# A change to a kernel

A Trainium2 kernel in raw Bass. Each change is traced through the code before it is run; then its result is given, and at the end why.

## The inputs

The reference program's inputs, by name, type and shape:

~~~text
x: float32 [64, 128, 256]
ctx_1024: float32 [64, 128, 256]
g_xattn: float32 [2]
g_ffn: float32 [2]
L0_ffn_w1: float32 [1024, 256]
L0_ffn_conv_w: float32 [1024, 1, 3]
L0_ffn_conv_b: float32 [1024]
L0_ffn_w2: float32 [256, 1024]
L1_xattn_Wq: float32 [256, 256]
L1_xattn_Wk: float32 [256, 256]
L1_xattn_Wv: float32 [256, 256]
L1_ffn_gate_weight: float32 [8, 256]
L1_ffn_e_score_correction_bias: float32 [8]
L1_ffn_gate_proj: float32 [8, 128, 256]
L1_ffn_up_proj: float32 [8, 128, 256]
L1_ffn_down_proj: float32 [8, 256, 128]
~~~

## The kernel

This version passes the check below. Parts that the changes do not touch are left out, as marked.

~~~python
from contextlib import ExitStack
import concourse.bass as bass
from concourse import mybir
F32 = mybir.dt.float32
F16 = mybir.dt.float16
ALU = mybir.AluOpType
ACT = mybir.ActivationFunctionType
AX = mybir.AxisListType
P = 128
TILES = 64
D = 256
DC = D // P
HEADS = 16
DH = D // HEADS
SLOT = 4 * DH
VW = 2 * DH
# ... lines 17 to 19 left out
UNROLL = 8
HID = 1024
HC = HID // P
GT = 4
GROUPS = TILES // GT
# ... lines 25 to 28 left out
WS = 32.0
XS = 64.0
LN_EPS = 1e-5
MAGIC = 12582912.0
def reach(engine, semaphore, value):
    if isinstance(value, int) and value <= 0:
        return
    engine.wait_ge(semaphore, value)
def run_steps(engine, step, period, head, count, tail):
    for i in range(head):
        step(i, i % period)
    with engine.Fori(head // period, count // period) as j:
        for u in range(period):
            step(j * period + u, u)
    for i in range(count, count + tail):
        step(i, i % period)
def head_of(g, k):
    return 8 * (g // 2) + 2 * k + g % 2, g % 2
def inside(t, count):
# ... lines 48 to 78 stand in the diff
            pool.wait_ge(const_made, 1)
            nc.gpsimd.affine_select(out=m.ident32[:, :], in_=m.ident32[:, :], pattern=[[-1, P]], compare_op=ALU.is_equal,
                                    fill=0.0, base=0, channel_multiplier=1).then_inc(const_made, 1)
            pool.wait_ge(const_made, 2)
# ... lines 83 to 100 stand in the diff
            def _(sp):
# ... lines 102 to 126 stand in the diff
        hi = ctx.enter_context(nc.sbuf_tensor("proj_hi", [P, 3, DC, D], F16))
        lo = ctx.enter_context(nc.sbuf_tensor("proj_lo", [P, 3, DC, D], F16))
        loaded, hi_ok, lo_ok, turned, copied = (sem(f"proj_{n}") for n in ("loaded", "hi_ok", "lo_ok", "turned", "copied"))
        def start_loads(sp):
            for n, name in enumerate(("L1_xattn_Wq", "L1_xattn_Wk", "L1_xattn_Wv")):
                sp.dma_start(raw[:, n, :, :], io[name].rearrange("(c p) d -> p c d", p=P)).then_inc(loaded, 16)
        deviation_stage(nc, m, sem, "deviation", start_loads)
        block = ctx.enter_context(nc.Block())
        @block.vector
        def _(dve):
            dve.wait_ge(loaded, 48)
            dve.wait_ge(hi_ok, 1)
            nc.vector.scalar_tensor_tensor(out=lo[:], in0=raw[:], scalar=WS, in1=hi[:], op0=ALU.mult, op1=ALU.subtract).then_inc(lo_ok, 1)
            for n in range(4):
                dve.wait_ge(turned, n + 1)
                dst = (w_hi, w_lo)[n // 2][:, n % 2, :]
                nc.vector.tensor_copy(dst, psum[n % 2][:, 0:6 * P]).then_inc(copied, 1)
            dve.wait_ge(copied, 4)
        @block.scalar
        def _(act):
            act.wait_ge(loaded, 48)
            nc.scalar.activation(hi[:], raw[:], ACT.Copy, scale=WS).then_inc(hi_ok, 1)
        @block.gpsimd
        def _(pool):
            make_spread(pool)
        @block.tensor
        def _(pe):
            for n in range(4):
                pe.wait_ge((hi_ok, lo_ok)[n // 2], 1)
                reach(pe, copied, n - 1)
                src = (hi, lo)[n // 2]
                for k in range(6):
                    last = nc.tensor.transpose(psum[n % 2][:, k * P:(k + 1) * P],
                                               src[:, k // 2, k % 2, (n % 2) * P:(n % 2 + 1) * P], m.ident16[:, :])
                last.then_inc(turned, 1)
def recycle(nc, held):
    nc.clear_and_free_semaphores(held)
    with nc.Block() as block:
        @block.sync
        def _(sp):
            sp.nop()
def attention_stage(nc, io, m, layer, sem_scope):
    L = layer
    scale = WS if layer else 1.0
    TL, SL, EL, VL = (n + L for n in (1, 2, 3, 4))
    FL, last_lag = VL + 1, VL + 2
    head = UNROLL * (-(-last_lag // UNROLL))
    with ExitStack() as ctx:
        held = []
        ctx.callback(recycle, nc, held)
        def sem(name):
            held.append(nc.alloc_semaphore(f"a{layer}_{name}"))
            return held[-1]
        def sb(name, shape, dt):
            return ctx.enter_context(nc.sbuf_tensor(f"a{layer}_{name}", shape, dt))
        def bank(name, dt=F32):
            return ctx.enter_context(nc.psum_tensor(f"a{layer}_{name}", [P, 2048 // (4 if dt == F32 else 2)], dt))
        turn = [bank("turn0", F16), bank("turn1", F16)]
        spread = sb("spread", [P, PAIRS, P], F16)
        spread_made = sem("spread_made")
        def make_spread(pool):
            nc.gpsimd.memset(spread[:], scale * scale).then_inc(spread_made, 1)
            pool.wait_ge(spread_made, 1)
            nc.gpsimd.affine_select(out=spread[:], in_=spread[:], pattern=[[-1, PAIRS], [0, P]],
                                    compare_op=ALU.is_equal, fill=0.0, base=0, channel_multiplier=1).then_inc(spread_made, 1)
            pool.wait_ge(spread_made, 2)
            nc.gpsimd.affine_select(out=spread[:], in_=spread[:], pattern=[[-1, PAIRS], [0, P]],
                                    compare_op=ALU.not_equal, fill=scale * scale, base=-SLOT, channel_multiplier=1).then_inc(spread_made, 1)
            pool.wait_ge(spread_made, 3)
# ... lines 196 to 203 stand in the diff
        if layer:
            q_ps, kv_ps, out_t = bank("q_ps"), bank("kv_ps"), out
        else:
            out_t = bank("out_t")
        KR, VR = 2, (4 if layer else UNROLL)
        q_stack = sb("q_stack", [P, 2, HEADS, 4, DH], F16)
        k_stack = sb("k_stack", [P, KR, HEADS, 4, DH], F16)
        q_turned = sb("q_turned", [P, 4, HEADS // 2, P], F16)
        k_turned = sb("k_turned", [P, 4, HEADS // 2, P], F16)
        normed = sb("normed", [P, 2, D], F32)
        v_pad = sb("v_pad", [P, VR, HEADS, VW], F32)
# ... lines 215 to 217 left out
        neg_max = sb("neg_max", [P, 2, 2, SLOT], F16)
        neg_max_t = sb("neg_max_t", [P, 2, P], F16)
        rsum = sb("rsum", [P, HEADS], F32)
        mixed = sb("mixed", [P, 2, D], F32)
        gate = sb("gate", [P, 1], F32)
        if layer:
            split = sb("split", [P, 2, 4, D], F16)
            split_t = sb("split_t", [P, 2, 4 * DC, P], F16)
        made, nf_ok, qh_ok, ql_ok, kh_ok, kl_ok = (sem(n) for n in ("made", "nf_ok", "qh_ok", "ql_ok", "kh_ok", "kl_ok"))
        q_turn, k_turn, m_turn = sem("q_turn"), sem("k_turn"), sem("m_turn")
        q_copied, k_copied, m_copied = sem("q_copied"), sem("k_copied"), sem("m_copied")
        scores_ok, max_ok, neg_ok = sem("scores_ok"), sem("max_ok"), sem("neg_ok")
        scores_t_ok, exp_ok, v_ok = sem("scores_t_ok"), sem("exp_ok"), sem("v_ok")
        values_ok, evicted, out_ok, rsum_ok, out_read, fin_ok = (sem(n) for n in (
            "values_ok", "evicted", "out_ok", "rsum_ok", "out_read", "fin_ok"))
# ... lines 233 to 254 stand in the diff
                def _(sp):
                    sp.wait_ge(cl_ok, 3 * EXPERTS)
                    load_experts(nc, sp, io, m)
            heads = lambda ap: ap.rearrange("p (h d) -> p h d", h=HEADS)
            twice = lambda ap: ap.rearrange("p (h a d) -> p h a d", h=HEADS, a=1).broadcast_to([P, HEADS, 2, DH])
            block_of = lambda g: 2 * (g % 2) + g // 2
            @block.tensor
            def _(pe):
                def turn_maxima(t, u):
                    reach(pe, neg_ok, t + 1)
                    nc.tensor.transpose(score[-1][:, :].bitcast(F16)[:, 0:P], neg_max[:, u % 2, :, :].rearrange("p r n -> p (r n)"),
# ... lines 266 to 291 left out
                def do_values(t, u, g):
                    reach(pe, exp_ok, t * NG + (g + 1))
                    if g == 0:
                        reach(pe, v_ok, t + 1)
                        if layer:
# ... lines 297 to 299 left out
                    for k in range(HG):
                        h, _ = head_of(g, k)
                        last = nc.tensor.matmul(out_t[VW * k:VW * (k + 1), block_of(g) * P:(block_of(g) + 1) * P], v_pad[:, u % VR, h, :],
# ... lines 303 to 305 left out
                def turn_out(t):
                    reach(pe, evicted, t + 1)
                    if not layer:
# ... lines 309 to 317 left out
                def turn_q(i, t, u):
                    reach(pe, ql_ok, t + 1)
                    if layer and inside(i - 1, TILES):
# ... lines 321 to 323 left out
                    turn_stack(turn[0], q_stack[:, u % 2, :, :, :], q_turn)
# ... lines 325 to 376 left out
            def _(dve):
# ... lines 378 to 382 left out
                def step(i, u):
                    run_front, run_project = inside(i, TILES), layer and inside(i - 1, TILES)
                    run_turn, run_scores, run_exps, run_fin = (inside(i - lag, TILES) for lag in (TL, SL, EL, FL))
                    uT, uS, uE, uF = ((u - lag) % UNROLL for lag in (TL, SL, EL, FL))
# ... lines 387 to 389 left out
                    if run_front:
                        if layer:
# ... lines 392 to 396 left out
                        nc.vector.tensor_scalar(normed[:, u % 2, :], m.x[:, i, :], m.mean[:, bass.ds(i, 1)], m.rstd[:, bass.ds(i, 1)],
                                                ALU.subtract, ALU.mult).then_inc(nf_ok, 1)
# ... lines 399 to 401 left out
                    if layer and inside(i - 2, TILES):
                        reach(dve, kh_ok, i - 1)
                        nc.vector.scalar_tensor_tensor(out=k_stack[:, (u - 2) % 2, :, 1, :], in0=heads(kv_ps[:, 0:D]), scalar=0.0,
                                                       in1=k_stack[:, (u - 2) % 2, :, 0, :], op0=ALU.max, op1=ALU.subtract).then_inc(kl_ok, 1)
                        reach(dve, values_ok, i - 5)
                        nc.vector.tensor_scalar(v_pad[:, (u - 2) % VR, :, 0:DH], heads(kv_ps[:, D:2 * D]), 0.0, gate[:, 0:1],
                                                ALU.max, ALU.mult).then_inc(v_ok, 1)
                    if run_project:
                        reach(dve, qh_ok, i)
                        nc.vector.scalar_tensor_tensor(out=q_stack[:, (u - 1) % 2, :, 2, :], in0=heads(q_ps[:, 0:D]), scalar=0.0,
                                                       in1=q_stack[:, (u - 1) % 2, :, 0, :], op0=ALU.max, op1=ALU.subtract).then_inc(ql_ok, 1)
                    if run_scores:
                        take_max(i - SL, 1)
                    if run_fin:
# ... lines 416 to 418 left out
                        nc.vector.reciprocal(rsum[:, :], sums[:, :, DH]).then_inc(rsum_ok, 1)
# ... lines 420 to 422 left out
                    if run_fin:
                        reach(dve, rsum_ok, t + 1)
                        reach(dve, fin_ok, t - 1)
                        nc.vector.tensor_tensor(mixed[:, uF % 2, :].rearrange("p (n r d) -> p r n d", r=2, d=DH),
                                                out[:, :].rearrange("p (r n d) -> p r n d", r=2, d=VW)[:, :, :, 0:DH],
                                                rsum[:, :].rearrange("p (r n) -> p r n", r=2)[:, :, :, None].broadcast_to([P, 2, PAIRS, DH]),
                                                ALU.mult).then_inc(out_read, 1)
                    if run_scores:
                        take_max(i - SL, 2)
                    if run_scores:
                        take_max(i - SL, 3)
                        reach(dve, max_ok, (i - SL) * NG + NG)
                        nc.vector.tensor_scalar(neg_max[:, uS % 2, :, 0:PAIRS].rearrange("p r (a k) -> p r a k", k=HG),
                                                maxes[:, :].rearrange("p (a r k) -> p r a k", r=2, k=HG), -1.0 / (scale * scale), None,
                                                ALU.mult).then_inc(neg_ok, 1)
                    if layer and run_front:
                        reach(dve, s_turn, i + 1)
                        nc.vector.tensor_copy(split_t[:, u % 2, :, :], turn[0][:, :].rearrange("p (n k) -> p n k", k=P)).then_inc(s_copied, 1)
                    if inside(i - last_lag, TILES):
                        t = i - last_lag
                        reach(dve, fin_ok, t + 1)
                        nc.vector.bn_stats(m.stats[:, t, :], m.x[:, t, :])
                run_steps(dve, step, UNROLL, head, TILES, last_lag)
            @block.scalar
            def _(act):
                nc.scalar.preload_act_table(ACT.Exp)
                def do_exp(t, u, g):
                    reach(act, scores_t_ok, t * NG + (g + 1))
                    if g == 0:
                        reach(act, values_ok, t - 1)
                    nc.scalar.activation(exp32[:, u % 2, g, :], score_t[g % 2][:, :], ACT.Exp, scale=DH ** -0.5 / (scale * scale)).then_inc(exp_ok, 1)
# ... lines 454 to 461 stand in the diff
                            reach(act, s_turn, i - 1)
                            nc.scalar.activation(split[:, u % 2, 1, :], m.ctx[:, i, :], ACT.Copy).then_inc(ch_ok, 1)
                        else:
                            reach(act, k_turn, i - 1)
                            nc.scalar.activation(k_stack[:, u % KR, :, 0:3:2, :], twice(m.ctx[:, i, :]), ACT.Copy).then_inc(kh_ok, 1)
                    if layer and inside(i - 1, TILES):
                        reach(act, q_proj, i)
                        reach(act, k_turn, i - 2)
                        nc.scalar.activation(q_stack[:, (u - 1) % 2, :, 0:2, :], twice(q_ps[:, 0:D]), ACT.Relu).then_inc(qh_ok, 1)
                    if run_exps:
                        do_exp(i - EL, uE, 0)
                    if inside(i, TILES):
                        reach(act, nf_ok, i + 1)
                        if layer:
                            nc.scalar.activation(split[:, u % 2, 0, :], normed[:, u % 2, :], ACT.Copy).then_inc(nh_ok, 1)
                        else:
                            reach(act, q_turn, i - 1)
                            nc.scalar.activation(q_stack[:, u % 2, :, 0:2, :], twice(normed[:, u % 2, :]), ACT.Copy).then_inc(qh_ok, 1)
                    if run_exps:
                        do_exp(i - EL, uE, 1)
                    if inside(i - TL, TILES):
# ... lines 483 to 486 left out
                    if layer and inside(i - 1, TILES):
                        reach(act, kv_proj, i)
                        nc.scalar.activation(k_stack[:, (u - 1) % 2, :, 0:3:2, :], twice(kv_ps[:, 0:D]), ACT.Relu).then_inc(kh_ok, 1)
                    if run_exps:
                        do_exp(i - EL, uE, 3)
                    if inside(i - VL, TILES):
# ... lines 493 to 496 left out
                run_steps(act, step, UNROLL, head, TILES, last_lag)
            @block.gpsimd
            def _(pool):
                def step(i, u):
                    if inside(i, TILES):
                        if layer:
                            reach(pool, ch_ok, i + 1)
                            nc.gpsimd.tensor_tensor(split[:, u % 2, 3, :], m.ctx[:, i, :], split[:, u % 2, 1, :],
                                                    ALU.subtract).then_inc(cl_ok, 1)
                        else:
                            reach(pool, kh_ok, i + 1)
                            nc.gpsimd.tensor_tensor(k_stack[:, u % KR, :, 1, :], heads(m.ctx[:, i, :]), k_stack[:, u % KR, :, 0, :],
                                                    ALU.subtract).then_inc(kl_ok, 1)
                            nc.gpsimd.tensor_tensor(v_pad[:, u % VR, :, 0:DH], heads(m.ctx[:, i, :]),
                                                    gate[:, 0:1, None].broadcast_to([P, HEADS, DH]), ALU.mult).then_inc(v_ok, 1)
                            reach(pool, qh_ok, i + 1)
                            nc.gpsimd.tensor_tensor(q_stack[:, u % 2, :, 2, :], heads(normed[:, u % 2, :]), q_stack[:, u % 2, :, 0, :],
                                                    ALU.subtract).then_inc(ql_ok, 1)
                    if layer and inside(i, TILES):
                        reach(pool, nh_ok, i + 1)
                        nc.gpsimd.tensor_tensor(split[:, u % 2, 2, :], normed[:, u % 2, :], split[:, u % 2, 0, :],
                                                ALU.subtract).then_inc(nl_ok, 1)
                    if inside(i - FL, TILES):
                        t = i - FL
                        reach(pool, out_read, t + 1)
                        nc.gpsimd.tensor_tensor(m.x[:, t, :], m.x[:, t, :], mixed[:, (u - FL) % 2, :], ALU.add).then_inc(fin_ok, 1)
                run_steps(pool, step, UNROLL, head, TILES, last_lag)
def bitnet_stage(nc, io, m):
    lag, head = 3, 4
    with ExitStack() as ctx:
        def sem(name):
            return ctx.enter_context(nc.semaphore(f"b_{name}"))
        def sb(name, shape, dt=F32):
            return ctx.enter_context(nc.sbuf_tensor(f"b_{name}", shape, dt))
        def bank(name, dt=F32):
            return ctx.enter_context(nc.psum_tensor(f"b_{name}", [P, 2048 // (4 if dt == F32 else 2)], dt))
# ... lines 533 to 543 left out
        with ExitStack() as prep:
            raw = [prep.enter_context(nc.sbuf_tensor(f"b_raw{n}", [P, 2048], F32)) for n in range(2)]
# ... lines 546 to 551 left out
            def start_loads(sp):
                sp.dma_start(raw[0][:].rearrange("p (c d) -> p c d", c=HC), io["L0_ffn_w1"].rearrange("(c p) d -> p c d", p=P)).then_inc(w1_in, 16)
                sp.dma_start(raw[1][:].rearrange("p (c d) -> p c d", c=DC), io["L0_ffn_w2"].rearrange("(c p) d -> p c d", p=P)).then_inc(w_in, 16)
                with nc.allow_non_contiguous_dma(reason="small"):
                    sp.dma_start(taps[:], io["L0_ffn_conv_w"].rearrange("(c p) a k -> p c (a k)", p=P)).then_inc(taps_in, 16)
                    sp.dma_start(conv_b[:], io["L0_ffn_conv_b"].rearrange("(c p) -> p c", p=P)).then_inc(taps_in, 16)
            deviation_stage(nc, m, sem, "deviation", start_loads)
            block = prep.enter_context(nc.Block())
            @block.tensor
            def _(pe):
                pe.wait_ge(rows_ok, 2)
                nc.tensor.matmul(peaks[:, 0:2], m.ones32[:, :], rows[:, :], start=True, stop=True).then_inc(total_ok, 1)
                pe.wait_ge(chain, 13)
                for n in range(4):
                    reach(pe, copied, n - 1)
                    for k in range(8):
                        q = (n % 2) * 8 + k
                        a, b = (q % HC, q // HC) if n < 2 else (q % DC, q // DC)
                        width = D if n < 2 else HID
                        last = nc.tensor.transpose(turn[n % 2][:, k * P:(k + 1) * P],
                                                   tern[n // 2][:, a * width + b * P:a * width + (b + 1) * P], m.ident16[:, :])
                    last.then_inc(turned, 1)
            @block.vector
            def _(dve):
# ... lines 576 to 581 left out
                nc.vector.tensor_reduce(rows[:, 0:1], raw[0][:], AX.X, ALU.add, apply_absolute_value=True).then_inc(rows_ok, 1)
                dve.wait_ge(w_in, 16)
                nc.vector.tensor_reduce(rows[:, 1:2], raw[1][:], AX.X, ALU.add, apply_absolute_value=True).then_inc(rows_ok, 1)
# ... lines 585 to 621 left out
        with nc.Block() as block:
            @block.tensor
            def _(pe):
# ... lines 625 to 674 left out
            def _(dve):
                def convolve(t, u, c):
                    reach(dve, tap_l, t * HC + (c + 1))
                    dst = hidden[:, u % 2, c, :].rearrange("p (t k) -> p t k", k=P)[:, :, 0:P - 1]
                    nc.vector.scalar_tensor_tensor(out=dst, in0=hid[c % 2][:, :].rearrange("p (t k) -> p t k", k=P)[:, :, 1:P],
                                                   scalar=taps[:, c, 2:3], in1=dst, op0=ALU.mult, op1=ALU.add).then_inc(tap_r, 1)
# ... lines 681 to 689 left out
                def rescale(t, u, c):
                    if c == POOL_CHUNKS:
                        reach(dve, scales_ok, t + 1)
                    nc.vector.tensor_tensor(hidden[:, u % 2, c, :], hidden[:, u % 2, c, :], scales[:, :], ALU.mult).then_inc(mult_ok, 1)
                def round_hidden(t, u, n):
# ... lines 695 to 701 left out
                    nc.vector.tensor_scalar(ints[:, c, :], hidden[:, u % 2, c, :], MAGIC, MAGIC, ALU.add, ALU.subtract).then_inc(ints_ok, 1)
                def token_scales(t, u):
# ... lines 704 to 708 left out
                    nc.vector.reciprocal(scale_mid[:], peak_mid[:]).then_inc(mid_ok, 1)
                    nc.vector.tensor_scalar(back_mid[:, u % 2, :], peak_mid[:], out_back[:, 0:1], None, ALU.mult)
                    reach(dve, mid_ok, t * 4 + 3)
                    nc.vector.tensor_scalar(scale_mid[:], scale_mid[:], 127.0, None, ALU.mult).then_inc(mid_ok, 1)
# ... lines 713 to 716 left out
                def quantise(j, part):
# ... lines 718 to 726 left out
                    if part == 2:
# ... lines 728 to 730 left out
                        nc.vector.reciprocal(scale_in[:], peak_in[:]).then_inc(in_ok, 1)
                        nc.vector.tensor_scalar(back_in[:], peak_in[:], in_back[:, 0:1], None, ALU.mult)
                        reach(dve, in_ok, j * 4 + 3)
                        nc.vector.tensor_scalar(scale_in[:], scale_in[:], 127.0, None, ALU.mult).then_inc(in_ok, 1)
# ... lines 735 to 744 left out
                def step(j, u):
                    for c in range(HC + 2):
# ... lines 747 to 770 left out
                        if c == 7 and inside(j, GROUPS):
                            reach(dve, hi_ok, j + 1)
                            nc.vector.tensor_tensor(x_parts[:, 1, :, :], normed[:], x_parts[:, 0, :, :], ALU.subtract).then_inc(lo_ok, 1)
# ... lines 774 to 777 left out
            def _(act):
# ... lines 779 to 783 left out
                def step(j, u):
                    for c in range(HC + 3):
                        if c < HC and inside(j - 1, GROUPS):
# ... lines 787 to 793 left out
                            nc.scalar.activation(shifted[:, c % 2, :], hid[c % 2][:, :], ACT.Copy, scale=taps[:, c, 0:1]).then_inc(tap_l, 1)
# ... lines 795 to 811 left out
            def _(pool):
                def step(j, u):
                    for c in range(HC):
                        if inside(j - 1, GROUPS):
                            n = (j - 1) * HC + c
                            reach(pool, tap_l, n + 1)
                            reach(pool, tap_r, n + 1)
                            dst = hidden[:, (u - 1) % 2, c, :].rearrange("p (t k) -> p t k", k=P)[:, :, 1:P]
                            nc.gpsimd.tensor_tensor(dst, dst, shifted[:, c % 2, :].rearrange("p (t k) -> p t k", k=P)[:, :, 0:P - 1],
                                                    ALU.add).then_inc(conv_ok, 1)
                        if 4 <= c < 4 + POOL_CHUNKS and inside(j - 2, GROUPS):
                            if c == 4:
                                reach(pool, scales_ok, j - 1)
                            nc.gpsimd.tensor_tensor(hidden[:, (u - 2) % 2, c - 4, :], hidden[:, (u - 2) % 2, c - 4, :], scales[:, :],
                                                    ALU.mult).then_inc(pool_mult, 1)
                run_steps(pool, step, 2, head, GROUPS, lag)
def load_experts(nc, sp, io, m):
# ... lines 829 to 835 left out
    for c in range(DC):
        sp.dma_start(m.expert_raw[2][:, :, c * P:(c + 1) * P], down[c]).then_inc(m.expert_loaded[2], 16)
    for n, count in enumerate((16, 16, 32, 48)):
        sp.wait_ge(m.expert_loaded[n], count)
def expert_stage(nc, io, m):
    lag, head = 2, 2
    with ExitStack() as ctx:
        def sem(name):
            return ctx.enter_context(nc.semaphore(f"e_{name}"))
        def sb(name, shape, dt=F32):
            return ctx.enter_context(nc.sbuf_tensor(f"e_{name}", shape, dt))
        def bank(name, dt=F32):
            return ctx.enter_context(nc.psum_tensor(f"e_{name}", [P, 2048 // (4 if dt == F32 else 2)], dt))
# ... lines 849 to 851 left out
        wt = {name: sb(f"{name}_t", [P, 2, DC, EXPERTS * P], F16) for name in ("gate", "up")}
# ... lines 853 to 859 left out
        with ExitStack() as prep:
            raw, raw_r, loaded = m.expert_raw, m.router_raw, m.expert_loaded
# ... lines 862 to 872 left out
            def _(pool):
                nc.gpsimd.memset(select[:], 1.0 / (WS * WS)).then_inc(const_ok, 1)
                nc.gpsimd.memset(before4[:], 1.0).then_inc(const_ok, 1)
                nc.gpsimd.memset(before8[:], 1.0).then_inc(const_ok, 1)
                pool.wait_ge(const_ok, 3)
                nc.gpsimd.affine_select(out=before4[:], in_=before4[:], pattern=[[1, EGROUPS], [-1, EGROUPS]], compare_op=ALU.is_gt,
                                        fill=0.0, base=0, channel_multiplier=0).then_inc(const_ok, 1)
                nc.gpsimd.affine_select(out=before8[:], in_=before8[:], pattern=[[1, EXPERTS], [-1, EXPERTS]], compare_op=ALU.is_gt,
                                        fill=0.0, base=0, channel_multiplier=0).then_inc(const_ok, 1)
                nc.gpsimd.affine_select(out=select[:], in_=select[:], pattern=[[-1, EXPERTS], [0, P]], compare_op=ALU.is_equal,
                                        fill=0.0, base=0, channel_multiplier=1).then_inc(const_ok, 1)
                pool.wait_ge(const_ok, 6)
                nc.gpsimd.affine_select(out=select[:], in_=select[:], pattern=[[-1, EXPERTS], [0, P]], compare_op=ALU.not_equal,
                                        fill=1.0 / (WS * WS), base=-EXPERTS, channel_multiplier=1).then_inc(const_ok, 1)
                pool.wait_ge(const_ok, 7)
            @block.scalar
            def _(act):
                for n in range(4):
                    if n < 3:
                        act.wait_ge(loaded[n], 16 if n < 2 else 32)
                        nc.scalar.activation(hi[n][:], raw[n], ACT.Copy, scale=WS).then_inc(hi_made, 1)
                    for c in range(DC if n else 0):
                        act.wait_ge(hi_turned, 2 * (n - 1) + c + 1)
                        dst, blocks = turned_to(n - 1, 0, c)
                        nc.scalar.activation(dst, blocks(turn[c][:, :]), ACT.Copy).then_inc(hi_copied, 1)
                act.wait_ge(hi_copied, 6)
            @block.vector
            def _(dve):
                for n in range(4):
                    if n < 3:
                        dve.wait_ge(loaded[n], 16 if n < 2 else 32)
                        dve.wait_ge(hi_made, n + 1)
                        nc.vector.scalar_tensor_tensor(out=lo[n][:], in0=raw[n], scalar=WS, in1=hi[n][:],
                                                       op0=ALU.mult, op1=ALU.subtract).then_inc(lo_made, 1)
                    for c in range(DC if n else 0):
                        dve.wait_ge(lo_turned, 2 * (n - 1) + c + 1)
                        dst, blocks = turned_to(n - 1, 1, c)
                        nc.vector.tensor_copy(dst, blocks(turn_lo[c])).then_inc(lo_copied, 1)
                    if n == 0:
                        dve.wait_ge(loaded[3], 48)
                        nc.vector.tensor_copy(router[:, 0, :, :], raw_r[:]).then_inc(route_ok, 1)
                        dve.wait_ge(route_ok, 1)
                        nc.vector.tensor_tensor(router[:, 1, :, :], raw_r[:], router[:, 0, :, :], ALU.subtract).then_inc(route_ok, 1)
                        nc.vector.tensor_scalar(res_gate[:], m.tanh_gates[:, 3:4], 1.0 / WS, None, ALU.mult).then_inc(route_ok, 1)
                dve.wait_ge(lo_copied, 6)
                dve.wait_ge(route_ok, 3)
            @block.tensor
            def _(pe):
                for n in range(3):
                    for part, (made, turned, copied, dst, src) in enumerate((
                            (hi_made, hi_turned, hi_copied, turn, hi), (lo_made, lo_turned, lo_copied, turn_lo, lo))):
                        pe.wait_ge(made, n + 1)
                        for c in range(DC):
                            reach(pe, copied, 2 * n + c - 1)
                            for e in range(EXPERTS):
                                last = nc.tensor.transpose(dst[c][:, e * P:(e + 1) * P], src[n][:, e, c * P:(c + 1) * P], m.ident16[:, :])
                            last.then_inc(turned, 1)
# ... lines 930 to 951 left out
        with nc.Block() as block:
            @block.sync
            def _(sp):
                view = io["out"].rearrange("b s d -> s b d")
                def step(j, u):
                    if inside(j - 2, GROUPS):
                        t = j - 2
                        reach(sp, fin_ok, t + 1)
                        sp.dma_start(view[:, (t * GT):(t * GT) + GT, :] if isinstance(t, int) else view[:, bass.ds(t * GT, GT), :],
                                     m.x[:, (t * GT):(t * GT) + GT, :] if isinstance(t, int) else m.x[:, bass.ds(t * GT, GT), :]).then_inc(stored, 16)
                run_steps(sp, step, 2, head, GROUPS, lag)
                sp.wait_ge(stored, 16 * GROUPS)
            @block.tensor
            def _(pe):
# ... lines 966 to 1010 left out
                def step(j, u):
                    for e in range(EXPERTS):
                        if inside(j - 1, GROUPS):
# ... lines 1014 to 1017 left out
                            product(gate_ps, wt["gate"], u - 1, e).then_inc(gate_ok, 1)
# ... lines 1019 to 1037 left out
            def _(dve):
                nc.vector.memset(w_turned[:], 0.0).then_inc(w_zero, 1)
                dve.wait_ge(w_zero, 1)
                def expert(t, u, e):
# ... lines 1042 to 1044 left out
                    nc.vector.tensor_tensor(act1[:, p, :], sig[:, p, :], gate_ps[:, :], ALU.mult).then_inc(act1_ok, 1)
                    reach(dve, up_ok, n + 1)
                    reach(dve, act1_ok, n + 1)
                    nc.vector.tensor_tensor(act2[:, p, :], act1[:, p, :], up_ps[:, :], ALU.mult).then_inc(act2_ok, 1)
# ... lines 1049 to 1051 left out
                    nc.vector.tensor_tensor(act3[:, p, :], act2[:, p, :], weight_ps[:, :], ALU.mult).then_inc(act3_ok, 1)
                def route(j, piece):
# ... lines 1054 to 1058 left out
                    def ranks(values, count, above, equal, before, rank):
                        theirs = values[:, :, None, :].broadcast_to([P, GT, count, count])
                        own = values[:, :, :, None].broadcast_to([P, GT, count, count])
                        first = before[:, None, :, :].broadcast_to([P, GT, count, count])
# ... lines 1063 to 1079 left out
                    if piece == 2:
# ... lines 1081 to 1087 left out
                        nc.vector.tensor_tensor(w_parts[:, :, 1, :], weight[:], w_parts[:, :, 0, :], ALU.subtract).then_inc(w_ok, 1)
                        assert step[0] == CH
                w_ok_hi = sem("w_ok_hi")
                def step(j, u):
# ... lines 1092 to 1097 left out
                    for e in range(EXPERTS):
                        if inside(j - 1, GROUPS):
                            expert(j - 1, u - 1, e)
                        if e == 0 and inside(j - 2, GROUPS):
                            t = j - 2
                            reach(dve, down_ok, t * EXPERTS + EXPERTS)
                            for k in range(GT):
                                x = m.x[:, t * GT + k, :]
                                last = nc.vector.scalar_tensor_tensor(out=x, in0=out[k // 2][:, (k % 2) * D:(k % 2 + 1) * D],
                                                                      scalar=res_gate[:, 0:1], in1=x, op0=ALU.mult, op1=ALU.add)
# ... lines 1108 to 1118 left out
                run_steps(dve, step, 2, head, GROUPS, lag)
            @block.scalar
            def _(act):
                nc.scalar.preload_act_table(ACT.Sigmoid)
                def step(j, u):
                    if inside(j, GROUPS):
                        reach(act, norm_ok, j + 1)
                        reach(act, t_turn, 2 * j)
                        nc.scalar.activation(n_parts[:, 0, :, :], normed[:], ACT.Copy).then_inc(hi_ok, 1)
                    for e in range(EXPERTS):
                        if inside(j - 1, GROUPS):
                            n = (j - 1) * EXPERTS + e
                            reach(act, gate_ok, n + 1)
                            reach(act, act1_ok, n - 1)
                            nc.scalar.activation(sig[:, e % 2, :], gate_ps[:, :], ACT.Sigmoid, scale=1.0 / WS).then_inc(sig_ok, 1)
                        if inside(j - 1, GROUPS):
                            reach(act, act3_ok, n + 1)
                            reach(act, down_ok, n - 1)
                            nc.scalar.activation(a_parts[:, e % 2, 0, :], act3[:, e % 2, :], ACT.Copy).then_inc(ahi_ok, 1)
                        if e == 2 and inside(j, GROUPS):
                            reach(act, logits_ok, j + 1)
                            reach(act, w_ok, j)
                            nc.scalar.activation(score[:].rearrange("p t e -> p (t e)"), route_ps[:, 0:GT * EXPERTS], ACT.Sigmoid).then_inc(score_ok, 1)
                run_steps(act, step, 2, head, GROUPS, lag)
            @block.gpsimd
            def _(pool):
                def step(j, u):
                    if inside(j, GROUPS):
                        reach(pool, hi_ok, j + 1)
                        nc.gpsimd.tensor_tensor(n_parts[:, 1, :, :], normed[:], n_parts[:, 0, :, :], ALU.subtract).then_inc(lo_ok, 1)
                    for e in range(EXPERTS):
                        if inside(j - 1, GROUPS):
                            reach(pool, ahi_ok, (j - 1) * EXPERTS + (e + 1))
                            nc.gpsimd.tensor_tensor(a_parts[:, e % 2, 1, :], act3[:, e % 2, :], a_parts[:, e % 2, 0, :],
                                                    ALU.subtract).then_inc(alo_ok, 1)
                run_steps(pool, step, 2, head, GROUPS, lag)
def build_program(nc, io):
    with ExitStack() as ctx:
        m = Shared()
        def sb(name, shape, dt=F32):
            return ctx.enter_context(nc.sbuf_tensor(name, shape, dt))
        def sem(name):
            return ctx.enter_context(nc.semaphore(name))
        m.x = sb("x", [P, TILES, D])
        m.gates, m.tanh_gates = sb("gates", [P, 4]), sb("tanh_gates", [P, 4])
        m.ident32, m.ident16 = sb("ident32", [P, P]), sb("ident16", [P, P], F16)
        m.ones32 = sb("ones32", [P, P])
        m.stats = sb("stats", [P, TILES, 6])
        m.mean2 = sb("mean", [P, TILES])
        m.root = sb("root", [P, TILES])
        m.rstd2 = sb("rstd", [P, TILES])
        m.rstd, m.mean = m.rstd2[:, :], m.mean2[:, :]
        m.router_raw, m.router_bias = sb("router_raw", [P, DC, EXPERTS]), sb("router_bias", [P, EXPERTS])
# ... lines 1172 to 1178 stand in the diff
        m.rstd, m.mean = m.rstd2[:, :], m.mean2[:, :]
        attention_stage(nc, io, m, 1, sem)
        deviation_stage(nc, m, sem, "dev3")
        m.rstd, m.mean = (v[:, :].rearrange("p (j k) -> p j k", k=GT) for v in (m.rstd2, m.mean2))
        expert_stage(nc, io, m)
_INS = ["x", "ctx_1024", "g_xattn", "g_ffn", "L0_ffn_w1", "L0_ffn_conv_w", "L0_ffn_conv_b", "L0_ffn_w2",
        "L1_xattn_Wq", "L1_xattn_Wk", "L1_xattn_Wv", "L1_ffn_gate_weight", "L1_ffn_e_score_correction_bias",
        "L1_ffn_gate_proj", "L1_ffn_up_proj", "L1_ffn_down_proj"]
def kernel(**inputs):
    import numpy as np
# ... lines 1189 to 1192 left out
    arrays, io = {}, {}
    for name in _INS:
        a = np.ascontiguousarray(inputs[name])
        arrays[f"in_{name}"] = a
        io[name] = nc.dram_tensor(f"in_{name}", a.shape, mb.dt.from_np(a.dtype), kind="ExternalInput").ap()
    io["out"] = nc.dram_tensor("out", (TILES, P, D), mb.dt.float32, kind="ExternalOutput").ap()
    build_program(nc, io)
    result = run_bass_kernel_spmd(nc, [arrays], core_ids=[0])
    return result.results[0]["out"]
~~~

## The check

Each version is built for the chip and then run in the instruction-level simulator with its race detector on. The run must end, and the outputs must be finite and agree with the reference within bounds. A version can fail by a data race, a semaphore race, a deadlock, NaN or inf, wrong values, a read of memory that it has not written, or a refusal by the build. The simulator fills memory that was never written with NaN and refuses most reads of bytes that still belong to an earlier tile.

## Change 1, to the kernel above

~~~diff
--- before.py
+++ after.py
@@ -48,31 +48,38 @@
     return not isinstance(t, int) or 0 <= t < count
 class Shared:
     pass
-def load_stage(nc, io, m, sem):
-    chunks = 4
-    per = TILES // chunks
-    x_in = [sem(f"x_loaded{c}") for c in range(chunks)]
-    ctx_in = m.ctx_in = [sem(f"ctx_loaded{c}") for c in range(chunks)]
-    gates_in = sem("gates_loaded")
-    const_made = sem("constants_made")
-    tanh_made = sem("tanh_made")
+X_CUTS = (0, 16, 32, 48, 60, TILES)
+CTX_CUTS = (0, UNROLL, 32, TILES)
+def start_stage(nc, io, m, sem, fill_constants, make_spread):
+    x_in = [sem(f"x_loaded{c}") for c in range(len(X_CUTS) - 1)]
+    m.ctx_in = [sem(f"ctx_loaded{c}") for c in range(len(CTX_CUTS) - 1)]
+    gates_in, tanh_made, const_made = sem("gates_loaded"), sem("tanh_made"), sem("constants_made")
+    steps = deviation_signals(sem, "first")
     x_view = io["x"].rearrange("b s d -> s b d")
     ctx_view = io["ctx_1024"].rearrange("b s d -> s b d")
     with nc.Block() as block:
         @block.sync
         def _(sp):
-            for c in range(chunks):
-                sp.dma_start(m.x[:, c * per:(c + 1) * per, :], x_view[:, c * per:(c + 1) * per, :]).then_inc(x_in[c], 16)
-            for c in range(chunks):
-                sp.dma_start(m.ctx[:, c * per:(c + 1) * per, :], ctx_view[:, c * per:(c + 1) * per, :]).then_inc(ctx_in[c], 16)
-            sp.wait_ge(ctx_in[0], 16)
+            def load_x(c):
+                a, b = X_CUTS[c:c + 2]
+                sp.dma_start(m.x[:, a:b, :], x_view[:, a:b, :]).then_inc(x_in[c], 16)
+            def load_ctx(c):
+                a, b = CTX_CUTS[c:c + 2]
+                sp.dma_start(m.ctx[:, a:b, :], ctx_view[:, a:b, :]).then_inc(m.ctx_in[c], 16)
+            for c in range(len(x_in) - 1):
+                load_x(c)
+            load_ctx(0)
+            load_x(len(x_in) - 1)
+            for c in range(1, len(m.ctx_in)):
+                load_ctx(c)
         @block.scalar
         def _(act):
             act.dma_start(m.gates[:, 0:2], io["g_xattn"].rearrange("(a n) -> a n", a=1).broadcast_to([P, 2])).then_inc(gates_in, 16)
             act.dma_start(m.gates[:, 2:4], io["g_ffn"].rearrange("(a n) -> a n", a=1).broadcast_to([P, 2])).then_inc(gates_in, 16)
             act.wait_ge(gates_in, 32)
             nc.scalar.activation(m.tanh_gates[:, :], m.gates[:, :], ACT.Tanh).then_inc(tanh_made, 1)
-            act.wait_ge(tanh_made, 1)
+            nc.scalar.preload_act_table(ACT.Sqrt)
+            deviation_root(nc, act, m, steps)
         @block.gpsimd
         def _(pool):
             nc.gpsimd.memset(m.ident32[:, :], 1.0).then_inc(const_made, 1)
@@ -83,18 +90,40 @@
             nc.gpsimd.tensor_copy(m.ident16[:, :], m.ident32[:, :]).then_inc(const_made, 1)
             nc.gpsimd.memset(m.ones32[:, :], 1.0).then_inc(const_made, 1)
             pool.wait_ge(const_made, 4)
+            make_spread(pool)
         @block.vector
         def _(dve):
-            for c in range(chunks):
+            fill_constants(dve, tanh_made)
+            for c in range(len(x_in)):
                 dve.wait_ge(x_in[c], 16)
-                with dve.Fori(c * per // UNROLL, (c + 1) * per // UNROLL) as j:
-                    for u in range(UNROLL):
-                        nc.vector.bn_stats(m.stats[:, j * UNROLL + u, :], m.x[:, j * UNROLL + u, :])
+                for t in range(X_CUTS[c], X_CUTS[c + 1]):
+                    last = nc.vector.bn_stats(m.stats[:, t, :], m.x[:, t, :])
+            deviation_chain(nc, dve, m, steps)
+def deviation_signals(sem, name):
+    steps = Shared()
+    steps.joined, steps.biased, steps.rooted, steps.inverted = (sem(f"{name}_{n}") for n in ("joined", "biased", "rooted", "inverted"))
+    return steps
+def deviation_chain(nc, dve, m, steps):
+    even_mean, even_dev, odd_mean, odd_dev = (m.stats[:, :, k] for k in (1, 2, 4, 5))
+    nc.vector.tensor_tensor(m.mean2[:, :], even_mean, odd_mean, ALU.add).then_inc(steps.joined, 1)
+    nc.vector.tensor_tensor(m.root[:, :], even_mean, odd_mean, ALU.subtract).then_inc(steps.joined, 1)
+    nc.vector.tensor_tensor(m.rstd2[:, :], even_dev, odd_dev, ALU.add).then_inc(steps.joined, 1)
+    dve.wait_ge(steps.joined, 3)
+    nc.vector.tensor_scalar(m.mean2[:, :], m.mean2[:, :], 0.5, None, ALU.mult).then_inc(steps.joined, 1)
+    nc.vector.scalar_tensor_tensor(out=m.root[:, :], in0=m.root[:, :], scalar=D / 4.0, in1=m.root[:, :],
+                                   op0=ALU.mult, op1=ALU.mult).then_inc(steps.joined, 1)
+    dve.wait_ge(steps.joined, 5)
+    nc.vector.tensor_tensor(m.rstd2[:, :], m.rstd2[:, :], m.root[:, :], ALU.add).then_inc(steps.joined, 1)
+    dve.wait_ge(steps.joined, 6)
+    nc.vector.tensor_scalar(m.rstd2[:, :], m.rstd2[:, :], 1.0 / D, LN_EPS, ALU.mult, ALU.add).then_inc(steps.biased, 1)
+    dve.wait_ge(steps.rooted, 1)
+    nc.vector.reciprocal(m.rstd2[:, :], m.root[:, :]).then_inc(steps.inverted, 1)
+    dve.wait_ge(steps.inverted, 1)
+def deviation_root(nc, act, m, steps):
+    act.wait_ge(steps.biased, 1)
+    nc.scalar.activation(m.root[:, :], m.rstd2[:, :], ACT.Sqrt).then_inc(steps.rooted, 1)
 def deviation_stage(nc, m, sem, name, start_loads=None):
-    joined = sem(f"{name}_joined")
-    biased = sem(f"{name}_biased")
-    rooted = sem(f"{name}_rooted")
-    inverted = sem(f"{name}_inverted")
+    steps = deviation_signals(sem, name)
     with nc.Block() as block:
         if start_loads is not None:
             @block.sync
@@ -102,25 +131,10 @@
                 start_loads(sp)
         @block.vector
         def _(dve):
-            even_mean, even_dev, odd_mean, odd_dev = (m.stats[:, :, k] for k in (1, 2, 4, 5))
-            nc.vector.tensor_tensor(m.mean2[:, :], even_mean, odd_mean, ALU.add).then_inc(joined, 1)
-            nc.vector.tensor_tensor(m.root[:, :], even_mean, odd_mean, ALU.subtract).then_inc(joined, 1)
-            nc.vector.tensor_tensor(m.rstd2[:, :], even_dev, odd_dev, ALU.add).then_inc(joined, 1)
-            dve.wait_ge(joined, 3)
-            nc.vector.tensor_scalar(m.mean2[:, :], m.mean2[:, :], 0.5, None, ALU.mult).then_inc(joined, 1)
-            nc.vector.scalar_tensor_tensor(out=m.root[:, :], in0=m.root[:, :], scalar=D / 4.0, in1=m.root[:, :],
-                                           op0=ALU.mult, op1=ALU.mult).then_inc(joined, 1)
-            dve.wait_ge(joined, 5)
-            nc.vector.tensor_tensor(m.rstd2[:, :], m.rstd2[:, :], m.root[:, :], ALU.add).then_inc(joined, 1)
-            dve.wait_ge(joined, 6)
-            nc.vector.tensor_scalar(m.rstd2[:, :], m.rstd2[:, :], 1.0 / D, LN_EPS, ALU.mult, ALU.add).then_inc(biased, 1)
-            dve.wait_ge(rooted, 1)
-            nc.vector.reciprocal(m.rstd2[:, :], m.root[:, :]).then_inc(inverted, 1)
-            dve.wait_ge(inverted, 1)
+            deviation_chain(nc, dve, m, steps)
         @block.scalar
         def _(act):
-            act.wait_ge(biased, 1)
-            nc.scalar.activation(m.root[:, :], m.rstd2[:, :], ACT.Sqrt).then_inc(rooted, 1)
+            deviation_root(nc, act, m, steps)
 def projection_weights(nc, io, m, w_hi, w_lo, psum, make_spread, sem):
     with ExitStack() as ctx:
         raw = ctx.enter_context(nc.sbuf_tensor("proj_raw", [P, 3, DC, D], F32))
@@ -196,8 +210,6 @@
         if layer:
             w_hi, w_lo = sb("w_hi", [P, DC, 3 * D], F16), sb("w_lo", [P, DC, 3 * D], F16)
             projection_weights(nc, io, m, w_hi, w_lo, turn, make_spread, sem)
-        else:
-            deviation_stage(nc, m, sem, "deviation")
         score = [bank(f"score{n}") for n in range(1 if layer else 2)]
         score_t = [bank("score_t0"), bank("score_t1")]
         out = bank("out")
@@ -233,22 +245,25 @@
         if layer:
             nh_ok, nl_ok, ch_ok, cl_ok = sem("nh_ok"), sem("nl_ok"), sem("ch_ok"), sem("cl_ok")
             s_turn, s_copied, q_proj, kv_proj = sem("s_turn"), sem("s_copied"), sem("q_proj"), sem("kv_proj")
-        with nc.Block() as block:
-            @block.vector
-            def _(dve):
-                nc.vector.memset(q_stack[:, :, :, 3, :], 0.0).then_inc(made, 1)
-                nc.vector.memset(neg_max[:], 0.0).then_inc(made, 1)
-                nc.vector.memset(k_stack[:, :, :, 3, :], 0.0).then_inc(made, 1)
-                nc.vector.memset(v_pad[:], 0.0).then_inc(made, 1)
-                dve.wait_ge(made, 4)
-                nc.vector.memset(k_stack[:, :, :, 3, 0:1], 1.0).then_inc(made, 1)
-                nc.vector.memset(v_pad[:, :, :, DH:DH + 1], 1.0).then_inc(made, 1)
-                nc.vector.tensor_scalar(gate[:], m.tanh_gates[:, layer:layer + 1], 1.0 / scale, None, ALU.mult).then_inc(made, 1)
-                dve.wait_ge(made, 7)
-            if not layer:
-                @block.gpsimd
-                def _(pool):
-                    make_spread(pool)
+        def fill_constants(dve, tanh_made=None):
+            nc.vector.memset(q_stack[:, :, :, 3, :], 0.0).then_inc(made, 1)
+            nc.vector.memset(neg_max[:], 0.0).then_inc(made, 1)
+            nc.vector.memset(k_stack[:, :, :, 3, :], 0.0).then_inc(made, 1)
+            nc.vector.memset(v_pad[:], 0.0).then_inc(made, 1)
+            dve.wait_ge(made, 4)
+            nc.vector.memset(k_stack[:, :, :, 3, 0:1], 1.0).then_inc(made, 1)
+            nc.vector.memset(v_pad[:, :, :, DH:DH + 1], 1.0).then_inc(made, 1)
+            if tanh_made is not None:
+                dve.wait_ge(tanh_made, 1)
+            nc.vector.tensor_scalar(gate[:], m.tanh_gates[:, layer:layer + 1], 1.0 / scale, None, ALU.mult).then_inc(made, 1)
+            dve.wait_ge(made, 7)
+        if layer:
+            with nc.Block() as block:
+                @block.vector
+                def _(dve):
+                    fill_constants(dve)
+        else:
+            start_stage(nc, io, m, sem_scope, fill_constants, make_spread)
         with nc.Block() as block:
             if layer:
                 @block.sync
@@ -454,8 +469,8 @@
                 def step(i, u):
                     run_exps = inside(i - EL, TILES)
                     uE = (u - EL) % UNROLL
-                    if not layer and isinstance(i, int) and i == head - 1:
-                        for loaded in m.ctx_in[1:]:
+                    if not layer and isinstance(i, int) and i in (0, head - 1):
+                        for loaded in m.ctx_in[1:] if i else m.ctx_in[:1]:
                             act.wait_ge(loaded, 16)
                     if inside(i, TILES):
                         if layer:
@@ -1172,7 +1187,6 @@
         m.ctx = sb("ctx", [P, TILES, D])
         m.expert_raw = [m.ctx[:, n * EXPERTS:(n + 1) * EXPERTS, :] for n in range(3)]
         m.expert_loaded = [sem(f"expert_loaded{n}") for n in range(4)]
-        load_stage(nc, io, m, sem)
         attention_stage(nc, io, m, 0, sem)
         m.rstd, m.mean = (v[:, :].rearrange("p (j k) -> p j k", k=GT) for v in (m.rstd2, m.mean2))
         bitnet_stage(nc, io, m)
~~~

### Trace

1. The diff, hunk by hunk.
 - `load_stage` becomes `start_stage`. There are five x chunks (0,16,32,48,60,64) and three ctx chunks (0,8,32,64), and the wait of SP on `ctx_in[0]` is gone. ACT drops its wait on `tanh_made`, preloads Sqrt and runs `deviation_root`. Pool appends `make_spread`. DVE runs `fill_constants`, 64 unrolled `bn_stats`, then `deviation_chain`.
 - `deviation_stage` is factored into signals, chain and root, with the same instructions. The buffers are `m.stats`, `m.mean2`, `m.root` and `m.rstd2`.
 - The attention stage of layer 0 no longer calls `deviation_stage`.
 - The constants block becomes `fill_constants`. Layer 1 runs it alone in a block, and layer 0 passes it to `start_stage`.
 - ACT waits for `m.ctx_in[:1]` at i = 0 and for `[1:]` at i = head - 1.
 - `build_program` drops the `load_stage` call.

2. DMA chunks. `len(x_in)` is 5. SP issues x chunks 0 to 3, ctx chunk 0, x chunk 4 (tiles 60 to 63), and ctx chunks 1 and 2. Each has its own semaphore, raised by 16 once, so no two in-flight DMAs share a count. DVE waits 16 on `x_in[c]` and then reads tiles `X_CUTS[c]` to `X_CUTS[c+1]-1`: 0-15, 16-31, 32-47, 48-59, 60-63. That covers all 64, each after its own full count, which the Trainium skill's DMA page gives as the point where all data has landed. The loads are sound.

3. Is ctx read before it arrives? In layer 0, VL = 4 and FL = 5, so last_lag = 6 and head = 8. At i = 0 ACT waits for `m.ctx_in[:1]`, tiles 0 to 7, before `nc.scalar.activation(k_stack[:, u % KR, :, 0:3:2, :], twice(m.ctx[:, i, :]), ACT.Copy)`. At i = 7 it waits for both others, so tile 8 (the first Fori trip) and tile 63 have landed. The tail has i = 64 to 69, outside `(0, 7)`. Pool reads `m.ctx[:, i, :]` only behind `reach(pool, kh_ok, i + 1)`, which follows that activation on ACT. The dropped SP wait is replaced by these.

4. Semaphore lifetime. `m.ctx_in` comes from `sem_scope`, the outer `sem` of `build_program`, so `recycle(nc, held)` does not clear it while DMAs are in flight. `made` and `spread_made` are in `held` and end at their full counts inside the block: `dve.wait_ge(made, 7)` and `pool.wait_ge(spread_made, 3)`. The names `first_*` and `dev3_*` do not repeat. The four `first_*` semaphores stay held instead of being recycled, a growth of four; the total cannot be formed here.

5. The gate. Before, the block end ordered `m.tanh_gates`. Now ACT waits `gates_in` 32, writes it and raises `tanh_made`, and DVE has `dve.wait_ge(tanh_made, 1)` just before `nc.vector.tensor_scalar(gate[:], m.tanh_gates[...])`. The count goes 0 to 1 with one increment. ACT needs nothing from DVE to get there, so no cycle forms. The `made` counts in `fill_constants` are 4, then 7, as before.

6. Pool. `const_made` reaches 4 and is waited on, then `make_spread` writes `spread`, allocated before the call. Its memset, first select and second select give 1, 2, 3, each waited on. DVE touches neither buffer in this block.

7. ACT root. `act.wait_ge(steps.biased, 1)` precedes the Sqrt that reads `m.rstd2` and writes `m.root`. The last reader of `m.root` on DVE before that write is the add that raises `joined` to 6, and DVE waits for 6 before the instruction that raises `biased`. DVE then waits for `rooted` before the reciprocal. No cycle: ACT waits on DVE once, and DVE waits on ACT afterwards.

8. DVE across the new seam. Formerly the `bn_stats` loop ended a block and the chain began in the next block. Now both are in one DVE stream:
 `last = nc.vector.bn_stats(m.stats[:, t, :], m.x[:, t, :])` for t = 60, 61, 62, 63, then
 `nc.vector.tensor_tensor(m.mean2[:, :], even_mean, odd_mean, ALU.add).then_inc(steps.joined, 1)`, where `even_mean` is `m.stats[:, :, 1]` and `odd_mean` is `m.stats[:, :, 4]`.
 Question: what orders the write of `m.stats[:, 63, :]` before the read of column 63? The name `last` is assigned in every trip, but no `last.then_inc(...)` follows in the function. The last wait before the chain is `dve.wait_ge(x_in[4], 16)`, which sits before `bn_stats` of t = 60 and is raised by the DMA. The first wait inside the chain is `dve.wait_ge(steps.joined, 3)`, after three readers of `m.stats`.

9. Does one in-order queue suffice? The Trainium skill's VectorE page states that the DRAIN does not make a same-engine read-after-write safe: with no semaphore between two consecutive DVE operations, stale values were measured. It names the semaphore or one intervening DVE operation as a remedy. Here t = 63 is directly followed by the first reader, with nothing between. The bytes overlap: `bn_stats` writes six fp32 values at tile 63, and the reader takes indices 1 and 4 of that tile. The kernel's own chain waits at each such dependency (`joined` 3, 5, 6).

10. Could another engine's wait give the order indirectly? `tanh_made` was consumed before the loop. `biased`, `rooted` and `inverted` come after the reads. Block ends come later still. The pair stays unordered on every schedule.

11. Remaining places. `deviation_stage` for later layers puts the chain in a fresh block, so its `m.stats` writers are behind a block boundary as before. Layer 1's `fill_constants(dve)` with `tanh_made=None` reads `m.tanh_gates` long after its writer's block. Compute operands are unchanged in shape and dtype, and no buffer was added.

12. Weighing. Steps 2 to 7 hold: loads, ctx waits, gate, spread and the Sqrt handshake are each closed by a printed wait. Step 8 stays open: `m.stats` is written by the last `bn_stats` and read by the next DVE instruction without a semaphore. This occurs early, in the first block, and does not depend on timing. The forecast is a data race on `m.stats`, reported before any wrong value could matter.

Verdict before the run: it fails with a data race (chance of passing: 4 in 100).

### Result

The version failed with a data race.

~~~text
RaceCondition: Single-core race (core 0)
READ(stats) without proper synchronization with prior op WRITE(stats) which is DVE instruction #8, but this READ is only synchronized with DVE instructions through #7.
Prior Instruction I-99 : DVE BNStats wait:S[x_loaded0]>=16 out=[dt.float32@stats_set:[[384, 128], [1, 6]]] in=[dt.float32@x_set:[[16384, 128], [1, 256]]] 
Current Instruction I-167 : DVE TensorTensor out=[dt.float32@mean_set:[[64, 128], [1, 64]]] in=[dt.float32@stats_set+1:[[384, 128], [6, 64]], dt.float32@stats_set+4:[[384, 128], [6, 64]]] op=AluOpType.add  update:S[first_joined]++1
~~~

## Trying a fix

Step 8 found it. `I-99`, DVE instruction #8 behind `x_loaded0`, is the first `bn_stats`, after seven constant fills; `I-167`, raising `first_joined`, is the chain's first add. A repair must signal completion from the final `bn_stats` and wait before `deviation_chain`.

~~~diff
--- before.py
+++ after.py
@@ -56,4 +56,5 @@
     gates_in, tanh_made, const_made = sem("gates_loaded"), sem("tanh_made"), sem("constants_made")
     steps = deviation_signals(sem, "first")
+    stats_made = sem("stats_made")
     x_view = io["x"].rearrange("b s d -> s b d")
     ctx_view = io["ctx_1024"].rearrange("b s d -> s b d")
@@ -99,4 +100,6 @@
                 for t in range(X_CUTS[c], X_CUTS[c + 1]):
                     last = nc.vector.bn_stats(m.stats[:, t, :], m.x[:, t, :])
+            last.then_inc(stats_made, 1)
+            dve.wait_ge(stats_made, 1)
             deviation_chain(nc, dve, m, steps)
 def deviation_signals(sem, name):
~~~

The last of the 64 `bn_stats` raises `stats_made` once, and DVE waits for 1 before the chain reads `m.stats`. Earlier ones finish before it on the in-order queue, as other `last.then_inc` uses rely on. The signal needs no other engine, so no cycle forms. One more semaphore is held, and its total cannot be counted here; a second fault behind the first remains possible. Chance of passing: 90 in 100.

The patched version passed the check.

The run confirms that one increment on the t = 63 `bn_stats`, waited for before the chain, orders all 64 writes for the detector; the patched version was not run on a chip. The patch cures the fault. Two corrections: of "seven constant fills", the seventh computes `gate[:]`, and "must" is too strict, since the block end before the change also ordered these reads after the writes.

## Why change 1 failed

The message shows the deciding rule: queue order alone does not order a DVE read after an earlier DVE write of the same bytes; the write's completion must be waited for, by a semaphore, by an explicit drain or at a block end. Before the change, the block end of `load_stage` stood between the writes and the reads.

For the reported pair, 63 DVE instructions lie between, and the Trainium skill's VectorE page says that one removes the staleness. The t = 63 pair is adjacent and so exposed; the page measured other instruction pairs, so chip harm is possible but not settled.

The trace in hindsight. The forecast was right. Steps 8 and 9 decided it and hold. Step 8 followed t = 63, while the message names the first unsynchronized write, t = 0; both lack the same signal, and step 9 says so for all 64. The patched version leaves the DMA cuts, the ctx waits, the gate wait, `make_spread` and the Sqrt handshake as they were and passes, so the simulator found no fault in the places that steps 2 to 7 closed. The semaphore total in step 4 was left open because lines are left out; the patched version adds one more and still builds.

To carry over. When two blocks are merged into one, list what the removed block end ordered, and check that each such pair is still ordered by a completion that is waited for. For a run of DVE writes read later on DVE, an increment on the last writer, waited for before the first read, is enough.
